# A change to a kernel

A Trainium2 kernel in raw Bass. Each change is traced through the code before it is run; then its result is given, and at the end why.

## The inputs

From the reference program:

~~~python
kernel_name = 'mk_xattn_ffn_d1_seqx_r8_f5f931'
~~~

The reference program's inputs, by name, type and shape:

~~~text
x: float32 [4, 512, 128]
ctx_1024: float32 [4, 77, 128]
L0_xattn_w_q: float32 [128, 128]
L0_xattn_b_q: float32 [128]
L0_xattn_w_kv: float32 [128, 256]
L0_xattn_b_kv: float32 [256]
L0_xattn_w_out: float32 [128, 128]
L0_xattn_b_out: float32 [128]
L0_ffn_gate_w: float32 [8, 128]
L0_ffn_gate_b: float32 [8]
L0_ffn_w1: float32 [8, 128, 176]
L0_ffn_b1: float32 [8, 176]
L0_ffn_w3: float32 [8, 128, 176]
L0_ffn_b3: float32 [8, 176]
L0_ffn_w2: float32 [8, 176, 128]
L0_ffn_b2: float32 [8, 128]
L0_ffn_sw1: float32 [128, 176]
L0_ffn_sb1: float32 [176]
L0_ffn_sw3: float32 [128, 176]
L0_ffn_sb3: float32 [176]
L0_ffn_sw2: float32 [176, 128]
L0_ffn_sb2: float32 [128]
~~~

## The kernel

This version passes the check below. Parts that the changes do not touch are left out, as marked.

~~~python
from contextlib import ExitStack
import concourse.bass as bass
from concourse import mybir
from concourse.alu_op_type import AluOpType as ALU
B, S, D, Z = 4, 512, 128, 77
HEADS, HD = 16, 8
E, HID = 8, 176
P = 128
NT = S // P
HZ = HEADS * Z
NZC = -(-HZ // P)
HZP = NZC * P
HALF = HZ // 2
QUART = HZ // 4
VC = HD + 1
VW_W = HEADS * VC
WIN_HEADS = 11
NFC = -(-(E + 1) * HID // P)
NEC = E * HID // P
FP = NFC * P
BANK = 512
EPS = 1e-5
MASK = 1e12
GW = 96
REP = 3 * Z
CHUNKS = list(range(NEC, NFC)) + list(range(NEC))
assert NEC * P == E * HID
C_ID, C_HM, C_TRI, C_ZM, C_LT = 0, P, P + HEADS, P + HEADS + Z, P + HEADS + Z + NZC * HEADS
C_END = C_LT + E * E
V_BQ, V_BK, V_BV, V_B1, V_B3 = 0, 1, 2, 3, 3 + NFC
V_BO = V_B3 + NFC
V_GB = V_BO + D
V_END = V_GB + E
def build(nc, x, ctx_t, ctx_rep, w_q, w_kv, w_out, gate_wt, w1, w3, w2, b2, vecs, consts, sel_rows, out):
    f32, f32r = mybir.dt.float32, mybir.dt.float32r
    ACT = mybir.ActivationFunctionType
    AX = mybir.AxisListType.X
    st = ExitStack()
    with st:
        def sb(name, cols, dt=f32):
            return st.enter_context(nc.sbuf_tensor(name, [P, cols], dt))
        def bank(name, n=1):
            return st.enter_context(nc.psum_tensor(name, [P, n * BANK], f32))
        def sem(name):
            return st.enter_context(nc.semaphore(name))
# ... lines 46 to 55 left out
        w1_sb, w3_sb, w2_sb = sb("w1_sb", FP), sb("w3_sb", FP), sb("w2_sb", FP)
# ... lines 57 to 69 left out
        stats2, mv2, veps2, rstd2 = sb("stats2", NT * 6), sb("mv2", NT * 2), sb("veps2", NT), sb("rstd2", NT)
# ... lines 71 to 87 left out
        cgt, ceq = sb("cgt", NT * E * E), sb("ceq", NT * E * E)
        rank, chosen = sb("rank", NT * E), sb("chosen", NT * E)
        rw = sb("rw", NT * P)
        rwt = sb("rwt", S, f32r)
        u_sb = [sb(f"u_sb{i}", S) for i in range(2)]
        p_sb = [sb(f"p_sb{i}", S) for i in range(2)]
        t_sb = [sb(f"t_sb{i}", S) for i in range(2)]
        rb_sb = sb("rb_sb", S)
        pr_sb = [sb(f"pr_sb{i}", S) for i in range(2)]
        h_sb = [sb(f"h_sb{i}", S) for i in range(3)]
        h_hi = [sb(f"h_hi{i}", S, f32r) for i in range(3)]
        h_lo = [sb(f"h_lo{i}", S, f32r) for i in range(3)]
        y_sb = sb("y_sb", S)
        ps_lg = bank("ps_lg", 2)
        ps_t = bank("ps_t")
        ps_m = bank("ps_m")
        ps_u, ps_v = bank("ps_u"), bank("ps_v")
        ps_rb = bank("ps_rb")
        ps_y = bank("ps_y")
# ... lines 107 to 109 left out
        vw4 = vw[:, :].rearrange("p (c h v) -> p c h v", c=NZC, h=HEADS)
        rw3 = rw[:, :].rearrange("p (t n) -> p t n", t=NT)
        def tile_of(ap, t):
            return ap[:, t * P:(t + 1) * P]
        def group(g):
            return range(4 * g, min(4 * g + 4, NZC))
        def routed(n):
            return CHUNKS[n] < NEC
        NSH = NFC - NEC
        SPLIT = list(range(3, 8))
        AIDED = [2, 8, 9, 10, 11]
        def before(chunks, n):
            return sum(1 for i in chunks if i < n)
        x0_in, x_in = sem("x0_in"), sem("x_in")
        attn_in, wo_in = sem("attn_in"), sem("wo_in")
        ffn_in = sem("ffn_in")
        out_done = sem("out_done")
        pads = sem("pads")
        wq_split, k_proj, k_bias, k_split = sem("wq_split"), sem("k_proj"), sem("k_bias"), sem("k_split")
# ... lines 129 to 131 left out
        ln2_stats, ln2_mv, ln2_eps, ln2_rstd = (sem(n) for n in ("ln2_stats", "ln2_mv", "ln2_eps", "ln2_rstd"))
# ... lines 133 to 144 left out
        gate_ready, gchain, gexp_ready, gsub_ready = sem("gate_ready"), sem("gchain"), sem("gexp_ready"), sem("gsub_ready")
# ... lines 146 to 148 left out
        t_ready, rb_ready, pr_ready, h_ready = sem("t_ready"), sem("rb_ready"), sem("pr_ready"), sem("h_ready")
        h_hi_ready = sem("h_hi_ready")
        h_lo_ready, rb_moved = sem("h_lo_ready"), sem("rb_moved")
        down_done = sem("down_done")
        y_moved = sem("y_moved")
        N_ATTN_IN, N_FFN_IN, N_PADS = 6, 10, 13
        T0 = 4
        def pipeline(engine, body):
            body(0, None)
            with engine.Fori(1, B) as a:
                body(a, a - 1)
            body(None, B - 1)
        block = st.enter_context(nc.Block())
        @block.sync
        def _(sp):
            sp.dma_start(x_all[:, 0:S], x[0, :, :]).then_inc(x0_in, 16)
            sp.dma_start(vec[:, :], vecs).then_inc(attn_in, 16)
            sp.dma_start(wkv_sb[:, :], w_kv).then_inc(attn_in, 16)
            sp.dma_start(ctx_sb[:, :], ctx_t).then_inc(attn_in, 16)
            sp.dma_start(cst[:, :], consts).then_inc(attn_in, 16)
            sp.dma_start(wq_sb[:, :], w_q).then_inc(attn_in, 16)
            sp.dma_start(rep_cur[:, :], ctx_rep[:, 0:REP]).then_inc(attn_in, 16)
            sp.dma_start(x_all[:, S:B * S].rearrange("p (b n) -> p b n", b=B - 1),
                         x[1:B, :, :].rearrange("b p n -> p b n")).then_inc(x_in, 16)
            sp.dma_start(wo_sb[:, :], w_out).then_inc(wo_in, 16)
            sp.dma_start(w1_sb[:, 0:(E + 1) * HID], w1).then_inc(ffn_in, 16)
            sp.dma_start(w3_sb[:, 0:(E + 1) * HID], w3).then_inc(ffn_in, 16)
            sp.dma_start(w2_sb[:, 0:FP - D], w2[:, 0:FP - D]).then_inc(ffn_in, 16)
            last = (E + 1) * HID - (NFC - 1) * P
            sp.wait_ge(pads, 5)
            sp.dma_start(w2_sb[0:last, FP - D:FP], w2[0:last, FP - D:FP]).then_inc(ffn_in, 16)
            sp.dma_start(gw_sb[:, 0:E], gate_wt).then_inc(ffn_in, 16)
            for q in range(3):
                sp.dma_start(b2_sb[32 * q:32 * q + E + 1, :], b2).then_inc(ffn_in, 16)
            for q in range(2):
                sp.dma_start(sel_sb[32 * q:32 * q + E, :], sel_rows).then_inc(ffn_in, 16)
            def fetch(b):
                sp.wait_ge(vp_ready, 3 * b)
                sp.dma_start(rep_cur[:, :], ctx_rep[:, bass.ds(b * REP, REP)]).then_inc(rep_in, 16)
                sp.wait_ge(ln1_done, B * NT)
                sp.wait_ge(xt_ps_ready, b)
                sp.dma_start(xn1[:, :], x_all[:, bass.ds(b * S, S)]).then_inc(xn1_in, 16)
            def store(b):
                sp.wait_ge(y_moved, b + 2)
                sp.dma_start(out[b, :, :], y_sb[:, :]).then_inc(out_done, 16)
            fetch(1)
            with sp.Fori(2, B) as b:
                fetch(b)
                store(b - 2)
            store(B - 2)
            store(B - 1)
            sp.wait_ge(out_done, 16 * (B + 1))
        @block.gpsimd
        def _(pool):
            pool.memset(mhalf[:, :], -0.5).then_inc(pads, 1)
            for pad in (w2_sb[:, FP - D:FP], b2_sb[:, :], sel_sb[:, :], gw_sb[:, :], w1_sb[:, (E + 1) * HID:FP],
                        w3_sb[:, (E + 1) * HID:FP], lg[0][:, HZ:HZP], lg[1][:, HZ:HZP], rw[:, :]):
                pool.memset(pad, 0.0).then_inc(pads, 1)
            pool.wait_ge(pads, 10)
            for q in range(3):
                pool.memset(rw3[:, :, 32 * q + E:32 * q + E + 1], 1.0).then_inc(pads, 1)
            def rstd_step(out_, in_):
                return pool.tensor_tensor(out_, in_, mhalf[:, 0:in_.shape[1]], ALU.pow)
            def keys(a):
                pool.wait_ge(mx_ready, 2 * NT * a + 1)
                for kb, k in ((kb_hi, k_hi), (kb_lo, k_lo)):
                    pool.tensor_tensor(kb[:, :].rearrange("p (h z) -> p h z", h=HEADS),
                                       k[:, bass.ds(a * Z, Z)].bitcast(f32).unsqueeze(1).broadcast_to([P, HEADS, Z]),
                                       cst[:, C_HM:C_HM + HEADS].unsqueeze(2).broadcast_to([P, HEADS, Z]),
                                       ALU.mult).then_inc(kb_ready, 1)
            def weights():
                third = slice(64, 96)
                pool.wait_ge(w_his, 1)
                pool.wait_ge(xb_ready, 1)
                pool.tensor_tensor(b2_st[third, :], b2_sb[third, :], b2_st[third, :].bitcast(f32), ALU.subtract).then_inc(w_split, 1)
                pool.wait_ge(w_split, 1)
                for i, (lo, w, hi) in enumerate(((w1_lo, w1_sb, w1_hi), (w3_lo, w3_sb, w3_hi), (w2_lo, w2_sb, w2_hi))):
                    pool.wait_ge(w_his, 2 + i)
                    pool.tensor_tensor(lo[:, :], w[:, :], hi[:, :].bitcast(f32), ALU.subtract).then_inc(w_split, 1)
            def multiply(f, n):
                pool.wait_ge(p_ready, f * NFC + n + 3)
                pool.wait_ge(rb_moved, f * len(AIDED) + before(AIDED, n) + 2)
                pool.wait_ge(h_ready, f * NFC + n - 1)
                pool.tensor_tensor(pr_sb[n % 2][:, :], rb_sb[:, :], p_sb[n % 2][:, :], ALU.mult).then_inc(pr_ready, 1)
            def lower(f, n):
                k = f * NFC + n
                pool.wait_ge(h_hi_ready, f * len(SPLIT) + before(SPLIT, n) + 1)
                pool.wait_ge(down_done, k + 1)
                pool.tensor_tensor(h_lo[n % 3][:, :], h_sb[n % 3][:, :], h_hi[n % 3][:, :].bitcast(f32),
                                   ALU.subtract).then_inc(h_lo_ready, 1)
            def body(a, f):
                if f is None:
                    pool.wait_ge(ln1_eps, 1)
                    rstd_step(rstd1[:, 0:NT], veps1[:, 0:NT]).then_inc(ln1_rstd, 1)
                    pool.wait_ge(attn_in, 16 * N_ATTN_IN)
                    pool.wait_ge(k_split, 2)
                if a is not None:
                    keys(a)
                if f is None:
                    pool.wait_ge(ln1_eps, 2)
                    rstd_step(rstd1[:, NT:B * NT], veps1[:, NT:B * NT]).then_inc(ln1_rstd, 1)
                    pool.wait_ge(x_in, 16)
                    pool.wait_ge(x0_in, 16)
                    pool.tensor_tensor(xb_all[:, :].rearrange("p (t d) -> p t d", d=D),
                                       x_all[:, :].rearrange("p (t d) -> p t d", d=D),
                                       vec[:, V_BO:V_BO + D].unsqueeze(1).broadcast_to([P, B * NT, D]),
                                       ALU.add).then_inc(xb_ready, 1)
                    weights()
                for n in range(NFC):
                    if f is not None and n in SPLIT:
                        lower(f, n)
                    if f is not None and n in AIDED:
                        multiply(f, n)
                    if n == T0 + NT + 1 and a is not None:
                        pool.wait_ge(ln2_eps, a + 1)
                        rstd_step(rstd2[:, :], veps2[:, :]).then_inc(ln2_rstd, 1)
            pipeline(pool, body)
        @block.scalar
        def _(act):
            for s, credit in ((pt_moved, 1), (u_moved, 1), (y_moved, 1), (out_done, 16)):
                act.sem_inc(s, credit)
            act.wait_ge(k_proj, 1)
            act.activation(k_f[:, :], ps_t[:, 0:B * Z], ACT.Identity, bias=bk).then_inc(k_bias, 1)
            def weights(i):
                if i == 0:
                    act.wait_ge(ffn_in, 16 * N_FFN_IN)
                    act.wait_ge(pads, N_PADS)
                    act.activation(w2_sb[:, NEC * P:FP], w2_sb[:, NEC * P:FP], ACT.Copy, scale=0.5).then_inc(w2_half, 1)
                    act.activation(b2_st[:, :], b2_sb[:, :], ACT.Copy).then_inc(w_his, 1)
                if i == 2:
                    act.wait_ge(w2_half, 1)
                hi, w = ((w1_hi, w1_sb), (w3_hi, w3_sb), (w2_hi, w2_sb), (sel, sel_sb))[i]
                act.activation(hi[:, :], w[:, :], ACT.Copy).then_inc(w_his, 1)
            def normalise_2(a):
                act.wait_ge(ln2_shift, a + 1)
                for t in range(NT):
                    act.activation(tile_of(xn2, t), tile_of(x1, t), ACT.Identity,
                                   bias=nmr2[:, t:t + 1], scale=rstd2[:, t:t + 1]).then_inc(xn2_ready, 1)
            def xt_upper(a):
                act.wait_ge(xt_ps_ready, a + 1)
                act.activation(xt_hi[:, :], ps_t[:, :], ACT.Copy).then_inc(xt_hi_ready, 1)
            def q_upper(a):
                act.wait_ge(q_ps_ready, a + 1)
                act.activation(q_hi[:, :], ps_m[:, :], ACT.Identity, bias=bq).then_inc(q_hi_ready, 1)
            def exps(a, half):
                t, g = divmod(half, 2)
                part = lg[t % 2][:, g * HALF:(g + 1) * HALF]
                act.wait_ge(lg_sub, a * 2 * NT + half + 2)
                act.activation(part, part, ACT.Exp).then_inc(exp_done, 1)
            def move_pt(a, t, g):
                cols = min(BANK, HZP - g * BANK)
                act.wait_ge(pt_ps_ready, a * 3 * NT + 3 * t + g + 1)
                if t >= 2 and g == 0:
                    act.wait_ge(av_ready, a * NT + t - 1)
                act.activation(pt[t % 2][:, g * BANK:g * BANK + cols], ps_t[:, 0:cols], ACT.Copy).then_inc(pt_moved, 1)
            def move_aot(a):
                act.wait_ge(aot_ps_ready, a + 1)
                act.activation(aot[:, :], ps_t[:, :], ACT.Identity, bias=bv).then_inc(aot_ready, 1)
            def move_x2(a):
                act.wait_ge(x2_ps_ready, a + 1)
                act.activation(x2t[:, :], ps_t[:, :], ACT.Copy).then_inc(x2_ready, 1)
            def x2_upper(f):
                act.wait_ge(x2_ready, f + 1)
                act.wait_ge(v_ready, f * NFC + 1)
                act.activation(x2t_hi[:, :], x2t[:, :], ACT.Copy).then_inc(x2_hi_ready, 1)
            def router_exp(f):
                act.wait_ge(gsub_ready, f + 1)
                act.activation(ge[:, :], ge[:, :], ACT.Exp).then_inc(gexp_ready, 1)
            def rwt_upper(f):
                act.wait_ge(rwt_ps_ready, f + 1)
                act.activation(rwt[:, :], ps_t[:, :], ACT.Copy).then_inc(rwt_hi_ready, 1)
            def u_step(f, n):
                k, c = f * NFC + n, CHUNKS[n]
                act.wait_ge(u_ready, k + 1)
                act.wait_ge(p_ready, k + 1)
                act.activation(u_sb[n % 2][:, :], ps_u[:, :], ACT.Identity, bias=vec[:, V_B1 + c:V_B1 + c + 1]) \
                    .then_inc(u_moved, 1)
            def move_rb(f, n):
                if n not in AIDED:
                    return
                e = f * NEC + n - NSH
                act.wait_ge(rb_ready, e + 1)
                act.wait_ge(pr_ready, e + 1)
                act.activation(rb_sb[:, :], ps_rb[:, :], ACT.Copy).then_inc(rb_moved, 1)
            def tanh_step(f, n):
                act.wait_ge(p_ready, f * NFC + n + 3)
                act.activation(t_sb[n % 2][:, :], p_sb[n % 2][:, :], ACT.Tanh, scale=0.5).then_inc(t_ready, 1)
            def upper(f, n):
                if n not in SPLIT:
                    return
                k = f * NFC + n
                act.wait_ge(h_ready, k + 1)
                act.wait_ge(down_done, k + 1)
                act.activation(h_hi[n % 3][:, :], h_sb[n % 3][:, :], ACT.Copy).then_inc(h_hi_ready, 1)
            def move_y(f):
                act.wait_ge(down_done, f * NFC + NFC + 3)
                act.wait_ge(out_done, 16 * f + 16)
                act.activation(y_sb[:, :], ps_y[:, :], ACT.Copy).then_inc(y_moved, 1)
            def body(a, f):
                at, ff = a is not None, f is not None
                if ff:
                    tanh_step(f, 0)
                if at:
                    xt_upper(a)
                for n in range(1, NFC):
                    t = n - T0
                    if ff:
                        u_step(f, n)
                    if at and n == 1:
                        q_upper(a)
                    if at and 0 <= t < NT:
                        move_pt(a, t, 0)
                    if at and 0 <= t < NT:
                        move_pt(a, t, 1)
                    if at and t == NT + 1:
                        move_aot(a)
                    if ff and n == 3:
                        rwt_upper(f)
                    if ff:
                        upper(f, n - 1)
                        move_rb(f, n - 1)
                    if at and -1 <= t < NT - 1:
                        exps(a, 2 * t + 2)
                    if at and 0 <= t < NT:
                        move_pt(a, t, 2)
                    if at and t == NT + 2:
                        normalise_2(a)
                    if at and n == NFC - 1:
                        move_x2(a)
                        x2_upper(a)
                    if ff:
                        tanh_step(f, n)
                    if at and -1 <= t < NT - 1:
                        exps(a, 2 * t + 3)
                    if not ff and 0 <= t < 4:
                        weights(t)
                if ff:
                    upper(f, NFC - 1)
                if at:
                    router_exp(a)
                    u_step(a, 0)
                if ff:
                    move_y(f)
            pipeline(act, body)
        @block.vector
        def _(dve):
            for s, credit in ((lg_sub, 1), (mx_ready, 1), (vw_ready, 1), (p_ready, 2), (pr_ready, 1), (down_done, 3), (rb_moved, 1)):
                dve.sem_inc(s, credit)
            def ln1(first, tiles):
                for t in tiles:
                    dve.bn_stats(stats1[:, 6 * t:6 * t + 6], tile_of(x_all, t)).then_inc(ln1_stats, 1)
                for t in tiles:
                    dve.wait_ge(ln1_stats, t + 1)
# ... lines 402 to 404 left out
                dve.tensor_scalar(veps1[:, t0:t1], mv1[:, 2 * t0:2 * t1].rearrange("p (t s) -> p t s", s=2)[:, :, 1], EPS, None,
                                  ALU.add).then_inc(ln1_eps, 1)
            def normalise1(part, tiles):
                dve.wait_ge(ln1_rstd, part + 1)
                if part == 1:
                    dve.wait_ge(xb_ready, 1)
                for t in tiles:
                    dve.tensor_scalar(tile_of(xn1 if part == 0 else x_all, t), tile_of(x_all, t), mv1[:, 2 * t:2 * t + 1],
                                      rstd1[:, t:t + 1], ALU.subtract, ALU.mult).then_inc(ln1_done, 1)
            def xt_lower(a):
                dve.wait_ge(xt_hi_ready, a + 1)
                dve.tensor_tensor(xt_lo[:, :], ps_t[:, :], xt_hi[:, :].bitcast(f32), ALU.subtract).then_inc(xt_lo_ready, 1)
            def q_lower(a):
                dve.wait_ge(q_hi_ready, a + 1)
                dve.scalar_tensor_tensor(q_lo[:, :], ps_m[:, :], bq, q_hi[:, :].bitcast(f32),
                                         ALU.add, ALU.subtract).then_inc(q_lo_ready, 1)
            def values(a, g):
                c0, n = group(g)[0], len(group(g))
                dve.wait_ge(vp_ready, 3 * a + g + 1)
                dve.tensor_tensor(vw4[:, c0:c0 + n, :, 0:HD],
                                  (ps_m if g == 1 else ps_t)[:, 0:n * P].rearrange("p (c h v) -> p c h v", c=n, v=HD),
                                  cst[:, C_ZM + c0 * HEADS:C_ZM + (c0 + n) * HEADS]
                                  .rearrange("p (c h) -> p c h", c=n).unsqueeze(3).broadcast_to([P, n, HEADS, HD]),
                                  ALU.mult).then_inc(vw_ready, 1)
            def logits(a, half):
                t, g = divmod(half, 2)
                k = a * 2 * NT + half
                dst = lg[t % 2][:, g * HALF:(g + 1) * HALF].rearrange("p (a h z) -> p a h z", a=2, z=Z)
                m = mx[:, g * 8:g * 8 + 8].rearrange("p (a h) -> p a h", a=2)
                src = lg_half
                dve.wait_ge(lg_ready, k + 1)
                if half >= 4:
                    dve.wait_ge(pt_ps_ready, a * 3 * NT + 3 * (t - 1))
                if t == 0:
                    for i in range(2):
                        dve.tensor_tensor(dst[:, i], src[:, i],
                                          cst[:, C_TRI:C_TRI + Z].unsqueeze(1).broadcast_to([P, 4, Z]),
                                          ALU.subtract).then_inc(lg_masked, 1)
                    src = dst
                    dve.wait_ge(lg_masked, 4 * a + 2 * g + 2)
                dve.tensor_reduce(m, src, AX, ALU.max).then_inc(mx_ready, 1)
                dve.wait_ge(mx_ready, k + 2)
                dve.tensor_tensor(dst, src, m.unsqueeze(3).broadcast_to([P, 2, 4, Z]), ALU.subtract).then_inc(lg_sub, 1)
            def normalise(a, pr):
                src = ps_m[:, 0:2 * VW_W].rearrange("p (t h v) -> p t h v", t=2, v=VC)
                rd = rden[:, :].rearrange("p (t h) -> p t h", t=2)
                dve.wait_ge(av_ready, a * NT + 2 * pr + 2)
                dve.reciprocal(rd, src[:, :, :, HD]).then_inc(rden_ready, 1)
                dve.wait_ge(rden_ready, 2 * a + pr + 1)
                dve.tensor_tensor(ao[:, 2 * pr * P:2 * (pr + 1) * P].rearrange("p (t h v) -> p t h v", t=2, v=HD),
                                  src[:, :, :, 0:HD], rd.unsqueeze(3).broadcast_to([P, 2, HEADS, HD]),
                                  ALU.mult).then_inc(ao_ready, 1)
            def residual(a):
                dve.wait_ge(proj_ready, a + 1)
                dve.wait_ge(xb_ready, 1)
                dve.tensor_tensor(x1[:, :], ps_m[:, :], xb_all[:, bass.ds(a * S, S)], ALU.add).then_inc(x1_ready, 1)
            def stats2_step(a):
                dve.wait_ge(x1_ready, a + 1)
                for t in range(NT):
                    dve.bn_stats(stats2[:, 6 * t:6 * t + 6], tile_of(x1, t)).then_inc(ln2_stats, 1)
            def ln2(a):
                dve.wait_ge(ln2_stats, a * NT + NT)
                dve.memset(spare[:, :], 0.0)
                for t in range(NT):
                    dve.bn_aggr(mv2[:, 2 * t:2 * t + 2], stats2[:, 6 * t:6 * t + 6]).then_inc(ln2_mv, 1)
                dve.wait_ge(ln2_mv, a * NT + NT)
                dve.tensor_scalar(veps2[:, :], mv2[:, :].rearrange("p (t s) -> p t s", s=2)[:, :, 1], EPS, None,
                                  ALU.add).then_inc(ln2_eps, 1)
            def shift2(a):
                dve.wait_ge(ln2_rstd, a + 1)
                dve.scalar_tensor_tensor(nmr2[:, :], mv2[:, :].rearrange("p (t s) -> p t s", s=2)[:, :, 0], -1.0,
                                         rstd2[:, :], ALU.mult, ALU.mult).then_inc(ln2_shift, 1)
            def x2_lower(f):
                dve.wait_ge(x2_hi_ready, f + 1)
                dve.tensor_tensor(x2t_lo[:, :], x2t[:, :], x2t_hi[:, :].bitcast(f32), ALU.subtract).then_inc(x2_lo_ready, 1)
            LINKS = 11
            def link(f, i, ins):
                ins.then_inc(gchain, 1)
                dve.wait_ge(gchain, f * LINKS + i)
            def per_token(ap):
                return ap[:, :].unsqueeze(2).broadcast_to([P, NT, E])
            def tok(ap):
                return ap[:, :].rearrange("p (t e) -> p t e", t=NT)
            def router_scores(f):
                scores = ps_m[:, 0:NT * GW].rearrange("p (t n) -> p t n", t=NT)[:, :, 0:E]
                dve.wait_ge(gate_ready, f + 1)
                link(f, 1, dve.tensor_reduce(gmax[:, :], scores, AX, ALU.max))
                dve.tensor_tensor(tok(ge), scores, per_token(gmax), ALU.subtract).then_inc(gsub_ready, 1)
            def router_softmax(f):
                dve.wait_ge(gexp_ready, f + 1)
                link(f, 2, dve.tensor_reduce(gsum[:, :], tok(ge), AX, ALU.add))
                link(f, 3, dve.reciprocal(grec[:, :], gsum[:, :]))
                link(f, 4, dve.tensor_tensor(tok(gs), tok(ge), per_token(grec), ALU.mult))
                link(f, 5, dve.tensor_tensor(tok(gbias), tok(gs),
                                             vec[:, V_GB:V_GB + E].unsqueeze(1).broadcast_to([P, NT, E]), ALU.add))
            def router_rank(f):
                gt = cgt[:, :].rearrange("p (n f) -> p n f", f=E)
                mine = tok(gbias).unsqueeze(3).broadcast_to([P, NT, E, E])
                others = tok(gbias).unsqueeze(2).broadcast_to([P, NT, E, E])
                dve.tensor_tensor(cgt[:, :].rearrange("p (t e f) -> p t e f", e=E, f=E), others, mine, ALU.is_gt)
                last = dve.tensor_tensor(ceq[:, :].rearrange("p (t e f) -> p t e f", e=E, f=E), others, mine, ALU.is_equal)
                link(f, 6, last)
                eqt = ceq[:, :].rearrange("p (t n) -> p t n", t=NT)
                link(f, 7, dve.tensor_tensor(eqt, eqt, cst[:, C_LT:C_LT + E * E].unsqueeze(1).broadcast_to([P, NT, E * E]), ALU.mult))
                link(f, 8, dve.tensor_tensor(cgt[:, :], cgt[:, :], ceq[:, :], ALU.add))
                link(f, 9, dve.tensor_reduce(rank[:, :], gt, AX, ALU.add))
                link(f, 10, dve.tensor_scalar(chosen[:, :], rank[:, :], 2.0, None, ALU.is_lt))
                link(f, 11, dve.tensor_tensor(tok(gs), tok(gs), tok(chosen), ALU.mult))
                for q in range(3):
                    last = dve.tensor_copy(rw3[:, :, 32 * q:32 * q + E], tok(gs))
                last.then_inc(rw_ready, 1)
            def rwt_lower(f):
                dve.wait_ge(rwt_hi_ready, f + 1)
                dve.tensor_tensor(rwt[32:64, :], ps_t[32:64, :], rwt[32:64, :].bitcast(f32),
                                  ALU.subtract).then_inc(rwt_ready, 1)
            def p_step(f, n):
                k, c = f * NFC + n, CHUNKS[n]
                dve.wait_ge(v_ready, k + 2)
                dve.wait_ge(u_moved, k + 2)
                if n >= 2:
                    dve.wait_ge(t_ready, k - 1)
                    if not routed(n - 2):
                        dve.wait_ge(h_ready, k - 1)
                dve.scalar_tensor_tensor(p_sb[n % 2][:, :], ps_v[:, :], vec[:, V_B3 + c:V_B3 + c + 1],
                                         u_sb[n % 2][:, :], ALU.add, ALU.mult).then_inc(p_ready, 1)
            def multiply(f, n):
                if routed(n) and n not in AIDED:
                    k, e = f * NFC + n, f * NEC + n - NSH
                    dve.wait_ge(h_ready, k - 1)
                    dve.wait_ge(p_ready, k + 3)
                    dve.wait_ge(rb_ready, e + 1)
                    dve.tensor_tensor(pr_sb[n % 2][:, :], ps_rb[:, :], p_sb[n % 2][:, :], ALU.mult).then_inc(pr_ready, 1)
            def gate(f, n):
                k, src = f * NFC + n, p_sb[n % 2]
                if routed(n):
                    dve.wait_ge(pr_ready, f * NEC + n - NSH + 2)
                    src = pr_sb[n % 2]
                dve.wait_ge(t_ready, k + 1)
                dve.wait_ge(down_done, k + 1)
                dve.scalar_tensor_tensor(h_sb[n % 3][:, :], t_sb[n % 2][:, :], 1.0, src[:, :],
                                         ALU.add, ALU.mult).then_inc(h_ready, 1)
            def h_step(f, n):
                multiply(f, n)
                gate(f, n)
            def body(a, f):
                at, ff = a is not None, f is not None
                if not ff:
                    dve.wait_ge(x0_in, 16)
                    ln1(0, range(0, NT))
                    dve.wait_ge(attn_in, 16 * N_ATTN_IN)
                    dve.tensor_copy(wq_hi[:, :], wq_sb[:, :]).then_inc(wq_split, 1)
                    dve.wait_ge(wq_split, 1)
                    dve.tensor_tensor(wq_lo[:, :], wq_sb[:, :], wq_hi[:, :].bitcast(f32), ALU.subtract).then_inc(wq_split, 1)
                    dve.wait_ge(k_bias, 1)
                    dve.tensor_copy(k_hi[:, :], k_f[:, :]).then_inc(k_split, 1)
                    dve.wait_ge(k_split, 1)
                    dve.tensor_tensor(k_lo[:, :], k_f[:, :], k_hi[:, :].bitcast(f32), ALU.subtract).then_inc(k_split, 1)
                    dve.wait_ge(pads, N_PADS)
                    normalise1(0, range(0, NT))
                    dve.tensor_copy(vw4[:, :, :, HD], cst[:, C_ZM:C_ZM + NZC * HEADS].rearrange("p (c h) -> p c h", c=NZC)) \
                        .then_inc(ones_ready, 1)
                if ff:
                    router_softmax(f)
                    h_step(f, 0)
                if at:
                    xt_lower(a)
                for n in range(1, NFC):
                    t = n - T0
                    if at and t == 2:
                        normalise(a, 0)
                    if at and t == NT:
                        normalise(a, 1)
                    if at and n == 1:
                        q_lower(a)
                    if ff and n == 1:
                        p_step(f, n)
                        router_rank(f)
                    if at and n == 2:
                        values(a, 0)
                        values(a, 1)
                    if ff and n == 2:
                        p_step(f, n)
                        h_step(f, n - 1)
                    if ff and n == 3:
                        rwt_lower(f)
                    if ff and n >= 3:
                        h_step(f, n - 1)
                    if at and -1 <= t < NT - 1:
                        logits(a, 2 * t + 2)
                    if at and t == NT + 1:
                        residual(a)
                    if at and t == NT + 2:
                        ln2(a)
                    if ff and n >= 3:
                        p_step(f, n)
                    if at and n == 3:
                        values(a, 2)
                    if at and -1 <= t < NT - 1:
                        logits(a, 2 * t + 3)
                    if at and t == NT + 1:
                        stats2_step(a)
                    if at and t == NT + 2:
                        shift2(a)
                    if not ff and n == 1:
                        dve.wait_ge(x_in, 16)
                        ln1(1, range(NT, B * NT))
                    if not ff and n == 4:
# ... lines 612 to 623 left out
        def _(pe):
            pe.sem_inc(v_ready, 1)
            def three(dst, hi, lo, mhi, mlo, start=True, stop=True):
                pe.matmul(dst, hi, mhi, start=start, stop=False)
                pe.matmul(dst, hi, mlo, start=False, stop=False)
                return pe.matmul(dst, lo, mhi, start=False, stop=stop)
            def transposes(src):
                for t in range(NT):
                    last = pe.transpose(tile_of(ps_t, t), tile_of(src, t), ident)
                return last
# ... lines 634 to 636 left out
            def turn_x(a):
                if type(a) is int:
                    pe.wait_ge(ln1_done, NT)
                else:
                    pe.wait_ge(xn1_in, 16 * a)
                transposes(xn1).then_inc(xt_ps_ready, 1)
            def queries(a, f):
                pe.wait_ge(xt_hi_ready, a + 1)
                pe.wait_ge(xt_lo_ready, a + 1)
                if f is None:
                    pe.wait_ge(wq_split, 2)
                else:
                    pe.wait_ge(gsub_ready, f + 1)
                three(ps_m[:, :], wq_hi[:, :], wq_lo[:, :], xt_hi[:, :], xt_lo[:, :]).then_inc(q_ps_ready, 1)
            def values(a, g, f):
                if g == 0:
                    if type(a) is not int:
                        pe.wait_ge(rep_in, 16 * a)
                    pe.wait_ge(xt_hi_ready, a + 1)
                    pe.wait_ge(xt_lo_ready, a + 1)
                elif g == 1:
                    pe.wait_ge(q_hi_ready, a + 1)
                    pe.wait_ge(q_lo_ready, a + 1)
                elif f is not None:
                    pe.wait_ge(rwt_ready, f + 1)
                else:
                    pe.wait_ge(vw_ready, 3 * a + 2)
                dst = ps_m if g == 1 else ps_t
                for c in group(g):
                    o = c * P % Z
                    last = pe.matmul(tile_of(dst, c - 4 * g), rep_cur[:, o:o + P], wkv_sb[:, D:2 * D], start=True, stop=True)
                last.then_inc(vp_ready, 1)
            def logits(a, half):
                t, g = divmod(half, 2)
                k = a * 2 * NT + half
                if half == 0:
                    pe.wait_ge(kb_ready, 2 * a + 2)
                    pe.wait_ge(q_hi_ready, a + 1)
                    pe.wait_ge(q_lo_ready, a + 1)
                pe.wait_ge(lg_sub, k + 1)
                for i in range(2):
                    cols = slice(g * HALF + i * QUART, g * HALF + (i + 1) * QUART)
                    last = three(ps_lg[:, i * BANK:i * BANK + QUART], tile_of(q_hi, t), tile_of(q_lo, t), kb_hi[:, cols], kb_lo[:, cols])
                last.then_inc(lg_ready, 1)
            def turn_probs(a, t, g):
                k = a * 3 * NT + 3 * t + g
                if g == 0:
                    pe.wait_ge(exp_done, a * 2 * NT + 2 * t + 2)
                    if t == 0:
                        pe.wait_ge(vw_ready, 3 * a + 4)
                pe.wait_ge(pt_moved, k + 1)
                for c in group(g):
                    last = pe.transpose(tile_of(ps_t, c - 4 * g), tile_of(lg[t % 2], c), ident)
                last.then_inc(pt_ps_ready, 1)
            def weigh(a, t):
                pe.wait_ge(pt_moved, a * 3 * NT + 3 * t + 4)
# ... lines 693 to 698 left out
                for c in range(NZC):
                    w0 = 0 if c == 0 else min(c * P // Z, HEADS - WIN_HEADS) * VC
                    w1_ = VW_W if c == 0 else w0 + WIN_HEADS * VC
                    last = pe.matmul(ps_m[:, o + w0:o + w1_], tile_of(pt[t % 2], c),
                                     vw[:, c * VW_W + w0:c * VW_W + w1_], start=(c == 0), stop=(c == NZC - 1))
                last.then_inc(av_ready, 1)
            def turn_ao(a):
                pe.wait_ge(ao_ready, 2 * a + 2)
                transposes(ao).then_inc(aot_ps_ready, 1)
            def project(a):
                pe.wait_ge(aot_ready, a + 1)
                pe.wait_ge(wo_in, 16)
                for t in range(NT):
                    last = pe.matmul(tile_of(ps_m, t), tile_of(aot, t), wo_sb[:, :], start=True, stop=True)
                last.then_inc(proj_ready, 1)
            def turn_x2(a):
                pe.wait_ge(xn2_ready, a * NT + NT)
                transposes(xn2).then_inc(x2_ps_ready, 1)
            def router(a):
                pe.wait_ge(x2_ready, a + 1)
                pe.wait_ge(ffn_in, 16 * N_FFN_IN)
                for t in range(NT):
                    last = pe.matmul(ps_m[:, t * GW:(t + 1) * GW], tile_of(x2t, t), gw_sb[:, :], start=True, stop=True)
                last.then_inc(gate_ready, 1)
            def up_u(f, n):
                k, c = f * NFC + n, CHUNKS[n]
                pe.wait_ge(u_moved, k + 1)
                three(ps_u[:, :], tile_of(w1_hi, c), tile_of(w1_lo, c), x2t_hi[:, :], x2t_lo[:, :]).then_inc(u_ready, 1)
            def up_v(f, n):
                k, c = f * NFC + n, CHUNKS[n]
                pe.wait_ge(p_ready, k + 2)
                three(ps_v[:, :], tile_of(w3_hi, c), tile_of(w3_lo, c), x2t_hi[:, :], x2t_lo[:, :]).then_inc(v_ready, 1)
            def spread(f, n):
                if n - 1 in AIDED:
                    pe.wait_ge(rb_moved, f * len(AIDED) + before(AIDED, n - 1) + 2)
                else:
                    pe.wait_ge(pr_ready, f * NEC + n - NSH + 1)
                pe.matmul(ps_rb[:, :], tile_of(sel, CHUNKS[n]), rwt[:, :], start=True, stop=True).then_inc(rb_ready, 1)
            def down(f, n, stop=False):
                c = CHUNKS[n]
                if n in SPLIT:
                    pe.wait_ge(h_lo_ready, f * len(SPLIT) + before(SPLIT, n) + 1)
                else:
                    pe.wait_ge(h_ready, f * NFC + n + 1)
                    return pe.matmul(ps_y[:, :], tile_of(w2_sb, c), h_sb[n % 3][:, :], start=False, stop=stop).then_inc(down_done, 1)
                return three(ps_y[:, :], tile_of(w2_hi, c), tile_of(w2_lo, c), h_hi[n % 3][:, :], h_lo[n % 3][:, :],
                             start=False, stop=stop).then_inc(down_done, 1)
            def start_y(f):
                pe.wait_ge(rwt_ready, f + 1)
                pe.wait_ge(y_moved, f + 1)
                pe.matmul(ps_y[:, :], b2_st[:, :], rwt[:, :], start=True, stop=False)
                for t in range(NT):
                    pe.matmul(tile_of(ps_y, t), tile_of(x1, t), ident, start=False, stop=False)
            def turn_rw(a, f):
                pe.wait_ge(rw_ready, f + 1)
                if a is not None:
                    pe.wait_ge(vw_ready, 3 * a + 2)
                transposes(rw).then_inc(rwt_ps_ready, 1)
            def body(a, f):
# ... lines 758 to 760 left out
                for n in range(1, NFC):
# ... lines 762 to 764 left out
                    if ff and n == 1:
                        up_v(f, n)
                    if at and n == 1:
                        queries(a, f)
                        values(a, 0, f)
                    if at and n == 2:
                        values(a, 1, f)
                    if ff and n == 2:
                        up_v(f, n)
                    if ff and n == 3:
                        turn_rw(a, f)
                    if at and n == 3:
                        logits(a, 0)
                    if ff and n == 3:
                        up_v(f, n)
                        start_y(f)
                        spread(f, n - 1)
                        down(f, n - 3)
                    if at and n == 3:
                        values(a, 2, f)
                        logits(a, 1)
                    if ff and n >= 4:
                        spread(f, n - 1)
                    if at and 0 <= t < NT:
                        turn_probs(a, t, 0)
                    if at and 0 <= t < NT - 1:
                        logits(a, 2 * t + 2)
                    if at and 0 <= t < NT:
                        turn_probs(a, t, 1)
                    if ff and n >= 4:
                        down(f, n - 3)
                    if at and t == NT + 1:
                        project(a)
                    if at and 0 <= t < NT:
                        turn_probs(a, t, 2)
                    if at and n == NFC - 1:
                        turn_x2(a)
                    if ff and n >= 4:
                        up_v(f, n)
                    if at and 0 <= t < NT - 1:
                        logits(a, 2 * t + 3)
                    if at and 0 <= t < NT:
                        weigh(a, t)
                    if at and t == NT:
                        turn_ao(a)
                if ff:
                    spread(f, NFC - 1)
                    down(f, NFC - 3)
# ... lines 813 to 823 left out
def kernel(**inputs):
# ... lines 825 to 829 left out
    def rows(v, n):
        flat = np.concatenate([v.reshape(-1), np.zeros(n * P - v.size, f)])
        return flat.reshape(n, P).T
# ... lines 833 to 836 left out
    def up(w, sw):
        return np.concatenate([w.transpose(1, 0, 2).reshape(D, E * HID), sw], axis=1)
# ... lines 839 to 863 left out
    args = [nc.dram_tensor(k, v.shape, mybir.dt.from_np(v.dtype), kind="ExternalInput").ap() for k, v in arrays.items()]
    out = nc.dram_tensor("out", (B, D, S), mybir.dt.float32, kind="ExternalOutput").ap()
# ... lines 866 to 869 left out
~~~

## The check

Each version is built for the chip and then run in the instruction-level simulator with its race detector on. The run must end, and the outputs must be finite and agree with the reference within bounds. A version can fail by a data race, a semaphore race, a deadlock, NaN or inf, wrong values, a read of memory that it has not written, or a refusal by the build. The simulator fills memory that was never written with NaN and refuses most reads of bytes that still belong to an earlier tile.

## Change 1, to the kernel above

~~~diff
--- before.py
+++ after.py
@@ -94,7 +94,7 @@
         t_sb = [sb(f"t_sb{i}", S) for i in range(2)]
         rb_sb = sb("rb_sb", S)
         pr_sb = [sb(f"pr_sb{i}", S) for i in range(2)]
-        h_sb = [sb(f"h_sb{i}", S) for i in range(3)]
+        h_sb = [sb(f"h_sb{i}", S) for i in range(4)]
         h_hi = [sb(f"h_hi{i}", S, f32r) for i in range(3)]
         h_lo = [sb(f"h_lo{i}", S, f32r) for i in range(3)]
         y_sb = sb("y_sb", S)
@@ -116,6 +116,8 @@
         def routed(n):
             return CHUNKS[n] < NEC
         NSH = NFC - NEC
+        def h_slot(n):
+            return n % 3 if n else 3
         SPLIT = list(range(3, 8))
         AIDED = [2, 8, 9, 10, 11]
         def before(chunks, n):
@@ -234,7 +236,7 @@
                 k = f * NFC + n
                 pool.wait_ge(h_hi_ready, f * len(SPLIT) + before(SPLIT, n) + 1)
                 pool.wait_ge(down_done, k + 1)
-                pool.tensor_tensor(h_lo[n % 3][:, :], h_sb[n % 3][:, :], h_hi[n % 3][:, :].bitcast(f32),
+                pool.tensor_tensor(h_lo[n % 3][:, :], h_sb[h_slot(n)][:, :], h_hi[n % 3][:, :].bitcast(f32),
                                    ALU.subtract).then_inc(h_lo_ready, 1)
             def body(a, f):
                 if f is None:
@@ -255,13 +257,13 @@
                                        ALU.add).then_inc(xb_ready, 1)
                     weights()
                 for n in range(NFC):
+                    if n == T0 + NT + 2 and a is not None:
+                        pool.wait_ge(ln2_eps, a + 1)
+                        rstd_step(rstd2[:, :], veps2[:, :]).then_inc(ln2_rstd, 1)
                     if f is not None and n in SPLIT:
                         lower(f, n)
                     if f is not None and n in AIDED:
                         multiply(f, n)
-                    if n == T0 + NT + 1 and a is not None:
-                        pool.wait_ge(ln2_eps, a + 1)
-                        rstd_step(rstd2[:, :], veps2[:, :]).then_inc(ln2_rstd, 1)
             pipeline(pool, body)
         @block.scalar
         def _(act):
@@ -279,9 +281,9 @@
                     act.wait_ge(w2_half, 1)
                 hi, w = ((w1_hi, w1_sb), (w3_hi, w3_sb), (w2_hi, w2_sb), (sel, sel_sb))[i]
                 act.activation(hi[:, :], w[:, :], ACT.Copy).then_inc(w_his, 1)
-            def normalise_2(a):
+            def normalise_2(a, tiles):
                 act.wait_ge(ln2_shift, a + 1)
-                for t in range(NT):
+                for t in tiles:
                     act.activation(tile_of(xn2, t), tile_of(x1, t), ACT.Identity,
                                    bias=nmr2[:, t:t + 1], scale=rstd2[:, t:t + 1]).then_inc(xn2_ready, 1)
             def xt_upper(a):
@@ -339,15 +341,13 @@
                 k = f * NFC + n
                 act.wait_ge(h_ready, k + 1)
                 act.wait_ge(down_done, k + 1)
-                act.activation(h_hi[n % 3][:, :], h_sb[n % 3][:, :], ACT.Copy).then_inc(h_hi_ready, 1)
+                act.activation(h_hi[n % 3][:, :], h_sb[h_slot(n)][:, :], ACT.Copy).then_inc(h_hi_ready, 1)
             def move_y(f):
                 act.wait_ge(down_done, f * NFC + NFC + 3)
                 act.wait_ge(out_done, 16 * f + 16)
                 act.activation(y_sb[:, :], ps_y[:, :], ACT.Copy).then_inc(y_moved, 1)
             def body(a, f):
                 at, ff = a is not None, f is not None
-                if ff:
-                    tanh_step(f, 0)
                 if at:
                     xt_upper(a)
                 for n in range(1, NFC):
@@ -358,10 +358,7 @@
                         q_upper(a)
                     if at and 0 <= t < NT:
                         move_pt(a, t, 0)
-                    if at and 0 <= t < NT:
                         move_pt(a, t, 1)
-                    if at and t == NT + 1:
-                        move_aot(a)
                     if ff and n == 3:
                         rwt_upper(f)
                     if ff:
@@ -369,24 +366,26 @@
                         move_rb(f, n - 1)
                     if at and -1 <= t < NT - 1:
                         exps(a, 2 * t + 2)
+                    if at and t == NT:
+                        move_aot(a)
+                    if at and t == NT + 3:
+                        normalise_2(a, range(0, 2))
+                    if ff:
+                        tanh_step(f, n)
+                    if at and t == NT + 3:
+                        normalise_2(a, range(2, NT))
                     if at and 0 <= t < NT:
                         move_pt(a, t, 2)
-                    if at and t == NT + 2:
-                        normalise_2(a)
-                    if at and n == NFC - 1:
-                        move_x2(a)
-                        x2_upper(a)
-                    if ff:
-                        tanh_step(f, n)
                     if at and -1 <= t < NT - 1:
                         exps(a, 2 * t + 3)
                     if not ff and 0 <= t < 4:
                         weights(t)
-                if ff:
-                    upper(f, NFC - 1)
                 if at:
+                    move_x2(a)
+                    x2_upper(a)
                     router_exp(a)
                     u_step(a, 0)
+                    tanh_step(a, 0)
                 if ff:
                     move_y(f)
             pipeline(act, body)
@@ -497,17 +496,18 @@
                 link(f, 4, dve.tensor_tensor(tok(gs), tok(ge), per_token(grec), ALU.mult))
                 link(f, 5, dve.tensor_tensor(tok(gbias), tok(gs),
                                              vec[:, V_GB:V_GB + E].unsqueeze(1).broadcast_to([P, NT, E]), ALU.add))
-            def router_rank(f):
-                gt = cgt[:, :].rearrange("p (n f) -> p n f", f=E)
+            def router_compare(f):
                 mine = tok(gbias).unsqueeze(3).broadcast_to([P, NT, E, E])
                 others = tok(gbias).unsqueeze(2).broadcast_to([P, NT, E, E])
                 dve.tensor_tensor(cgt[:, :].rearrange("p (t e f) -> p t e f", e=E, f=E), others, mine, ALU.is_gt)
                 last = dve.tensor_tensor(ceq[:, :].rearrange("p (t e f) -> p t e f", e=E, f=E), others, mine, ALU.is_equal)
-                link(f, 6, last)
+                last.then_inc(gchain, 1)
+            def router_choose(f):
+                dve.wait_ge(gchain, f * LINKS + 6)
                 eqt = ceq[:, :].rearrange("p (t n) -> p t n", t=NT)
                 link(f, 7, dve.tensor_tensor(eqt, eqt, cst[:, C_LT:C_LT + E * E].unsqueeze(1).broadcast_to([P, NT, E * E]), ALU.mult))
                 link(f, 8, dve.tensor_tensor(cgt[:, :], cgt[:, :], ceq[:, :], ALU.add))
-                link(f, 9, dve.tensor_reduce(rank[:, :], gt, AX, ALU.add))
+                link(f, 9, dve.tensor_reduce(rank[:, :], cgt[:, :].rearrange("p (n f) -> p n f", f=E), AX, ALU.add))
                 link(f, 10, dve.tensor_scalar(chosen[:, :], rank[:, :], 2.0, None, ALU.is_lt))
                 link(f, 11, dve.tensor_tensor(tok(gs), tok(gs), tok(chosen), ALU.mult))
                 for q in range(3):
@@ -541,11 +541,8 @@
                     src = pr_sb[n % 2]
                 dve.wait_ge(t_ready, k + 1)
                 dve.wait_ge(down_done, k + 1)
-                dve.scalar_tensor_tensor(h_sb[n % 3][:, :], t_sb[n % 2][:, :], 1.0, src[:, :],
+                dve.scalar_tensor_tensor(h_sb[h_slot(n)][:, :], t_sb[n % 2][:, :], 1.0, src[:, :],
                                          ALU.add, ALU.mult).then_inc(h_ready, 1)
-            def h_step(f, n):
-                multiply(f, n)
-                gate(f, n)
             def body(a, f):
                 at, ff = a is not None, f is not None
                 if not ff:
@@ -565,7 +562,7 @@
                         .then_inc(ones_ready, 1)
                 if ff:
                     router_softmax(f)
-                    h_step(f, 0)
+                    gate(f, 0)
                 if at:
                     xt_lower(a)
                 for n in range(1, NFC):
@@ -574,32 +571,42 @@
                         normalise(a, 0)
                     if at and t == NT:
                         normalise(a, 1)
-                    if at and n == 1:
-                        q_lower(a)
-                    if ff and n == 1:
-                        p_step(f, n)
-                        router_rank(f)
-                    if at and n == 2:
-                        values(a, 0)
-                        values(a, 1)
-                    if ff and n == 2:
-                        p_step(f, n)
-                        h_step(f, n - 1)
-                    if ff and n == 3:
-                        rwt_lower(f)
-                    if ff and n >= 3:
-                        h_step(f, n - 1)
-                    if at and -1 <= t < NT - 1:
-                        logits(a, 2 * t + 2)
                     if at and t == NT + 1:
                         residual(a)
                     if at and t == NT + 2:
                         ln2(a)
+                    if ff and n >= 4:
+                        multiply(f, n - 1)
+                        if n - 1 in SPLIT:
+                            gate(f, n - 1)
+                    if at and 0 <= t < NT - 1:
+                        logits(a, 2 * t + 2)
+                    if ff and n == 1:
+                        p_step(f, n)
+                        router_compare(f)
+                    if at and n == 1:
+                        q_lower(a)
+                    if ff and n == 1:
+                        router_choose(f)
+                    if at and n == 2:
+                        values(a, 0)
+                    if ff and n == 2:
+                        p_step(f, n)
+                    if at and n == 2:
+                        values(a, 1)
+                    if ff and n == 2:
+                        gate(f, 1)
+                    if ff and n == 3:
+                        rwt_lower(f)
                     if ff and n >= 3:
                         p_step(f, n)
                     if at and n == 3:
+                        logits(a, 0)
                         values(a, 2)
-                    if at and -1 <= t < NT - 1:
+                        logits(a, 1)
+                    if ff and n >= 3 and n - 1 not in SPLIT:
+                        gate(f, n - 1)
+                    if at and 0 <= t < NT - 1:
                         logits(a, 2 * t + 3)
                     if at and t == NT + 1:
                         stats2_step(a)
@@ -740,7 +747,7 @@
                     pe.wait_ge(h_lo_ready, f * len(SPLIT) + before(SPLIT, n) + 1)
                 else:
                     pe.wait_ge(h_ready, f * NFC + n + 1)
-                    return pe.matmul(ps_y[:, :], tile_of(w2_sb, c), h_sb[n % 3][:, :], start=False, stop=stop).then_inc(down_done, 1)
+                    return pe.matmul(ps_y[:, :], tile_of(w2_sb, c), h_sb[h_slot(n)][:, :], start=False, stop=stop).then_inc(down_done, 1)
                 return three(ps_y[:, :], tile_of(w2_hi, c), tile_of(w2_lo, c), h_hi[n % 3][:, :], h_lo[n % 3][:, :],
                              start=False, stop=stop).then_inc(down_done, 1)
             def start_y(f):
@@ -771,36 +778,39 @@
                         values(a, 1, f)
                     if ff and n == 2:
                         up_v(f, n)
-                    if ff and n == 3:
-                        turn_rw(a, f)
                     if at and n == 3:
                         logits(a, 0)
                     if ff and n == 3:
+                        turn_rw(a, f)
                         up_v(f, n)
                         start_y(f)
+                    if ff and n >= 3:
                         spread(f, n - 1)
+                    if ff and n in (3, 4):
                         down(f, n - 3)
+                    if ff and n == 4:
+                        up_v(f, n)
                     if at and n == 3:
                         values(a, 2, f)
                         logits(a, 1)
-                    if ff and n >= 4:
-                        spread(f, n - 1)
                     if at and 0 <= t < NT:
                         turn_probs(a, t, 0)
                     if at and 0 <= t < NT - 1:
                         logits(a, 2 * t + 2)
+                    if ff and t == NT - 1:
+                        down(f, n - 3)
                     if at and 0 <= t < NT:
                         turn_probs(a, t, 1)
-                    if ff and n >= 4:
+                    if ff and n > 4 and t != NT - 1:
                         down(f, n - 3)
                     if at and t == NT + 1:
                         project(a)
+                    if at and n == NFC - 1:
+                        turn_x2(a)
+                    if ff and n > 4:
+                        up_v(f, n)
                     if at and 0 <= t < NT:
                         turn_probs(a, t, 2)
-                    if at and n == NFC - 1:
-                        turn_x2(a)
-                    if ff and n >= 4:
-                        up_v(f, n)
                     if at and 0 <= t < NT - 1:
                         logits(a, 2 * t + 3)
                     if at and 0 <= t < NT:
~~~

### Trace

1. The hunks in order.
   - `h_sb` grows to 4 buffers; `h_slot(n)` gives slot 3 for n=0, else n%3. Pool `lower`, ACT `upper`, DVE `gate` and PE `down` use it.
   - Pool: the `rstd2` step moves from the end of n=9 to the start of n=10.
   - ACT: `normalise_2` is split into two ranges at n=11; `tanh_step(f, 0)` becomes `tanh_step(a, 0)` in the tail before `move_y`; `move_aot` goes to n=8; `move_x2`/`x2_upper` go to the tail; `move_pt(…, 2)` follows `tanh_step`; `upper(f, NFC-1)` is dropped.
   - DVE: `router_rank` splits in two; `h_step` is removed; `residual` and `ln2` move early; `gate` is early for SPLIT chunks and late otherwise; values and logits are reordered at n=2, 3.
   - PE: logits(0), `turn_rw`, `spread`, `down`, `up_v` and `turn_probs` are reordered.

2. Constants. NFC=13, NEC=11, NSH=2, CHUNKS=[11,12,0..10], T0=NT=4, n=1..12. SPLIT is 3..7 and AIDED is 2,8..11. Credits: p_ready 2, down_done 3, pr_ready 1.

3. Is every chunk still handled once? Gates: 0 at body start, 1 at n=2, 2 at the end of n=3, 3..7 early at n=4..8, 8..11 late at n=9..12. DVE multiplies 3..7 at n=4..8. PE downs: n=3 and 4 in the first place, n=7 through `t == NT - 1`, others through `n > 4 and t != NT - 1`. That gives 0..9 once each, then down(10). Chunk 12 and down 11, 12 lie in the partly left out `body`. `upper(f, 12)` returned at once because 12 is not in SPLIT.

4. Why slot 3? gate(f,0) waits `down_done >= k + 1`, which proves downs only to k-3, chunk 10 of the previous batch. Slot 0 holds chunk 12 there, and tanh(a,0) no longer follows `move_y(f)`. With slot 3 the last reader is down of the previous chunk 0, long covered. gate(f,1) uses slot 1, last read by chunk 10, proven. gate(f,2) uses slot 2, chunk 11, and its wait proves downs through chunk 12-1=11 and more. gate(f,3) uses slot 0, chunk 12, and waits down(f,0). All four users share `h_slot`; `h_hi`/`h_lo` hold only 3..7.

5. Can tanh(a,0) overwrite `t_sb[0]` while gate(f,12) reads it? It waits `p_ready >= 13a + 3`, p_step(a,0). The calls of gate(f,12) and p_step(a,0) are in the left out part of DVE's `body`, so their order is not printed. In the loop the same guard works with gate(n-2) ahead of p_step(n) on DVE, whose queue is strict FIFO by the Trainium skill's "PSUM — Partial Sum Buffer". The point remains a residual risk; no printed line contradicts it. `p_sb[0]` itself: u_step(a,0) follows tanh(f,12) on ACT, and p_step waits u_moved.

6. Does tanh(a,0) ahead of `move_y(f)` close a cycle? It needs up_v(a,0), which needs p_step(f,12), and u_step(a,0), which is ahead on ACT. The semaphore `y_moved` gates only start_y at n=3 of the next body and the store. Nothing before tanh(a,0) needs y_moved(f). The trip counts match: bodies with `at` run a=0..3, and `ff` bodies consume f=0..3.

7. x2. `x2_upper(a)` waits v_ready 13a+1, all up_v of f done, including up_v(12). PE at n=12 does turn_x2, then up_v(12). turn_x2 waits xn2_ready 4a+4 from ACT n=11. ACT then does tanh(12) before move_x2; tanh(12) needs up_v(12), which does not need move_x2. No cycle. The next writer of `ps_t`, turn_x, comes behind the router's wait on x2_ready.

8. LN2 chain. Residual (DVE n=9, first) waits project (PE n=9), behind spread(8) and down(6). spread(8) needs multiply(7), done at DVE n=8; down(6) needs lower(6), from upper(6) at ACT n=7. project needs move_aot at ACT n=8, fed by turn_ao at the end of PE n=8, fed by normalise(1) at DVE n=8. ln2 at n=10 waits stats from the end of n=9. Pool's rstd at n=10 follows multiply(9), whose rb_moved comes from ACT n=10. shift2 ends DVE n=10; ACT uses it at n=11. It closes without a loop.

9. n=1 and 2. DVE: p_step(1), compare, q_lower, choose. `last.then_inc(gchain, 1)` and the wait at 11f+6 keep link 6; no other gchain increment falls between. p_step(2) now precedes gate(1): it writes `p_sb[0]` and waits h_ready 13f+1 (gate 0) and t_ready 13f+1. PE values(1) needs q_hi/q_lo, both issued at n=1; up_v(2) follows. gate(1) needs tanh(1), from p_step(1). Good.

10. n=3. PE: logits(0), turn_rw, up_v(3), start_y, spread(2), down(0), values(2), logits(1). turn_rw overwrites `ps_t` after rw_ready and vw_ready 3a+2, values(0). DVE: rwt_lower, p_step(3), logits(0), values(2), logits(1), gate(2). values(2) on PE waits rwt_ready. PE logits(1) waits logits(0)'s lg_sub, ahead of DVE values(2). p_step(3) writes `p_sb[1]` with h_ready 13f+2, gate(1). gate(2) waits Pool multiply(2), which waits rb_moved(2) from ACT n=3, fed by spread(2). ACT has it before exps(0). No loop.

11. n=4, t=0. PE: spread(3) (rb_moved(2)), down(1), up_v(4), turn_probs(0,0), logits(2), turn_probs(0,1), turn_probs(0,2), logits(3), weigh(0). ACT: u_step, move_pt 0, 1, upper(3), exps(2), tanh(4), move_pt 2, exps(3). upper(3) needs gate(3), which DVE runs first with tanh(3) done. tanh(4) needs up_v(4), before turn_probs(0,2). DVE reads of `ps_rb` are guarded by rb_ready.

12. n=7. down(4) sits before turn_probs(3,1); it needs h_lo(4), from upper(4) at ACT n=5. up_v(7) needs p_step(6). In between ACT waits move_pt(3,0), then (3,1); these close no cycle. logits on DVE with half>=4 waits turn_probs of tile t-2, all three groups; at n=5 the value is 12a+3, given at n=4.

13. Do pr_ready's two producers stay in order? multiply(3) on DVE follows gate(2), which waited for Pool's multiply(2). Pool's multiply(8) waits p_step(8), issued after multiply(7), and rb_moved(8), whose `move_rb` waits for pr of 7. Each level has one possible set of increments. The reuse of `p_sb` by p_step(10) is covered by gate(8), which waited for Pool's multiply(8).

14. `t_sb`, `pr_sb`: gate(n-2) is issued in trip n-1, before p_step(n), also where gates are late. multiply's `h_ready >= k-1` covers `pr_sb`.

15. Names and space. `h_step` has no printed use left; the DVE tail is left out, so whether it calls it cannot be read. The fourth `h_sb` adds 2 KiB per partition; the total cannot be formed, and growth is small. No new operand kind appears.

16. Weighing. No fault follows from printed lines. The riskiest new access is tanh(a,0) writing `t_sb[0]`, closed by `act.wait_ge(p_ready, f * NFC + n + 3)` provided gate(f,12) is ahead of p_step(a,0); next is gate(f,0), closed by `return n % 3 if n else 3`. The forecast is a pass.

Verdict before the run: it passes the check (chance of passing: 84 in 100).

### Result

The version passed the check.

## Why change 1 passed

A near version failed with a data race:

~~~text
RaceCondition: Single-core race (core 0)
WRITE(h_sb0) without proper synchronization with prior op READ(h_sb0) which is PE instruction #450, but this WRITE is only synchronized with PE instructions through #448.
Prior Instruction I-2197 :  PE Matmult wait:S[h_ready]>=R[PE_tmp_2136] out=[dt.float32@ps_y_set:[[512, 128], [1, 512]]] in=[dt.float32@h_sb0_set:[[512, 128], [1, 512]], dt.float32@w2_sb_set+1280:[[1664, 128], [1, 128]]] start_tensor_calc=False stop_tensor_calc=True tile_size=(128, 128) tile_position=(0, 0)  update:S[down_done]++1
[cut]
~~~

From that version to this one (the hunks that bear on the fault; 2 others are left out):

~~~diff
--- before.py
+++ after.py
@@ -95,5 +95,5 @@
         rb_sb = sb("rb_sb", S)
         pr_sb = [sb(f"pr_sb{i}", S) for i in range(2)]
-        h_sb = [sb(f"h_sb{i}", S) for i in range(3)]
+        h_sb = [sb(f"h_sb{i}", S) for i in range(4)]
         h_hi = [sb(f"h_hi{i}", S, f32r) for i in range(3)]
         h_lo = [sb(f"h_lo{i}", S, f32r) for i in range(3)]
@@ -117,4 +117,6 @@
             return CHUNKS[n] < NEC
         NSH = NFC - NEC
+        def h_slot(n):
+            return n % 3 if n else 3
         SPLIT = list(range(3, 8))
         AIDED = [2, 8, 9, 10, 11]
@@ -540,5 +542,5 @@
                 dve.wait_ge(t_ready, k + 1)
                 dve.wait_ge(down_done, k + 1)
-                dve.scalar_tensor_tensor(h_sb[n % 3][:, :], t_sb[n % 2][:, :], 1.0, src[:, :],
+                dve.scalar_tensor_tensor(h_sb[h_slot(n)][:, :], t_sb[n % 2][:, :], 1.0, src[:, :],
                                          ALU.add, ALU.mult).then_inc(h_ready, 1)
             def body(a, f):
@@ -746,5 +748,5 @@
                 else:
                     pe.wait_ge(h_ready, f * NFC + n + 1)
-                    return pe.matmul(ps_y[:, :], tile_of(w2_sb, c), h_sb[n % 3][:, :], start=False, stop=stop).then_inc(down_done, 1)
+                    return pe.matmul(ps_y[:, :], tile_of(w2_sb, c), h_sb[h_slot(n)][:, :], start=False, stop=stop).then_inc(down_done, 1)
                 return three(ps_y[:, :], tile_of(w2_hi, c), tile_of(w2_lo, c), h_hi[n % 3][:, :], h_lo[n % 3][:, :],
                              start=False, stop=stop).then_inc(down_done, 1)
~~~

The weak place is DVE's `gate(f, 0)`. Its `dve.wait_ge(down_done, k + 1)` has k = 13f and a credit of 3, so it proves only 13f-2 downs, through n=10 of the previous batch. In the starting kernel the rest came indirectly: ACT ran `move_y`, which waits for every down, before `tanh_step(f, 0)`, and gate 0 waits for `t_ready`. The change puts `tanh_step(a, 0)` ahead of `move_y(f)`, so that cover is gone.

With three buffers, gate 0 and the previous n=12 share `h_sb0`. The near version's message names that pair. The prior op is a PE matmul reading `h_sb0` and `w2_sb_set+1280`, that is chunk 10, n=12, with `stop_tensor_calc=True`. The write is ordered only through #448, while the read is #450; that fits the two downs not proved, n=11 and n=12.

Here `return n % 3 if n else 3` sends n=0 to the fourth buffer in both `gate` and `down`. Its last reader is the previous batch's down 0. Slot 0 is next written by gate 3, whose wait proves down(f, 0) and so all earlier ones. The deciding rule, counting what a credited wait proves, comes from the code; the message confirms it.

On a chip. No chip run of this version is shown, and a pass in the simulator leaves that open.

The trace in hindsight. The forecast was right. Step 4 decided it: it counted the wait to chunk position 10, saw that `move_y` no longer precedes the tanh, and closed the hazard with slot 3. Step 9 is right about the order in "p_step(2) now precedes gate(1)" but false in its "now": at n=2 the starting kernel already issued `p_step(f, n)` before `h_step(f, n - 1)`. Step 5 leaned on left-out lines for the order of gate(f,12) and p_step(a,0), and step 7 on an unprinted order of turn_x behind the router. The pass settles both doubts for the simulator. Step 15's doubt about a left-out call of `h_step` is settled too, since the build and run completed.

To carry over. When a step moves ahead of a wait on the same queue, list the buffers that wait protected indirectly, and recount what each remaining credited wait proves at the batch boundary, where 13 chunks over three slots make n=12 and the next n=0 share a slot.
